# A change to a kernel

A Trainium2 kernel in raw Bass. Each change is traced through the code before it is run; then its result is given, and at the end why.

## The inputs

From the reference program:

~~~python
kernel_name = 'mk_perceiver_d2_seqx_r4_7bca7f'
~~~

The reference program's inputs, by name, type and shape:

~~~text
x: float32 [1, 128, 256]
ctx_1024: float32 [1, 12544, 256]
L0_xattn_wq: float32 [256, 1024]
L0_xattn_wk: float32 [256, 1024]
L0_xattn_wv: float32 [256, 256]
L0_attn_Wq: float32 [256, 256]
L0_attn_Wk: float32 [64, 256]
L0_attn_Wv: float32 [64, 256]
L0_attn_Wo: float32 [256, 256]
L0_ffn_w1_w: float32 [1024, 256]
L0_ffn_w1_s: float32 [1024]
L0_ffn_w2_w: float32 [1024, 256]
L0_ffn_w2_s: float32 [1024]
L0_ffn_h1_w: float32 [1024, 1024]
L0_ffn_h1_s: float32 [1024]
L0_ffn_h2_w: float32 [1024, 1024]
L0_ffn_h2_s: float32 [1024]
L0_ffn_w3_w: float32 [256, 1024]
L0_ffn_w3_s: float32 [256]
L1_xattn_w_sim: float32 [768]
L1_xattn_b_sim: float32 [1]
L1_xattn_W_qv: float32 [1024, 256]
L1_xattn_b_qv: float32 [256]
L1_attn_Q: float32 [16, 64, 256]
L1_attn_K: float32 [16, 64, 256]
L1_attn_V: float32 [16, 64, 256]
L1_attn_O: float32 [256, 1024]
L1_ffn_router_w: float32 [256, 16]
L1_ffn_expert_bias: float32 [16]
L1_ffn_shared_w1: float32 [1, 256, 1024]
L1_ffn_shared_b1: float32 [1, 1024]
L1_ffn_shared_w2: float32 [1, 1024, 256]
L1_ffn_shared_b2: float32 [1, 256]
L1_ffn_routed_w1: float32 [16, 256, 1024]
L1_ffn_routed_b1: float32 [16, 1024]
L1_ffn_routed_w2: float32 [16, 1024, 256]
L1_ffn_routed_b2: float32 [16, 256]
~~~

## The kernel

This version passes the check below. Parts that the changes do not touch are left out, as marked.

~~~python
from contextlib import ExitStack
import concourse.bass as bass
from concourse import mybir
import numpy as np
F32 = mybir.dt.float32
F32R = mybir.dt.float32r
ALU = mybir.AluOpType
ACT = mybir.ActivationFunctionType
AX = mybir.AxisListType
P = 128
D = 256
DK = D // P
EPS = 1e-5
BANK = 512
KIB = 1024
N_KEYS = 12544
CHUNK_TILES = 4
CHUNK = CHUNK_TILES * P
TAIL_TILES = (N_KEYS // P) % CHUNK_TILES
TAIL = TAIL_TILES * P
N_FULL = N_KEYS // CHUNK
X0_HEADS, X0_DK = 16, 64
X0_DV = D // X0_HEADS
X0_WIDTH = X0_HEADS * X0_DK
PAIRS = X0_HEADS // 2
QUADS = X0_HEADS // 4
BLOCKS = CHUNK // 32
A0_HEADS, A0_KV, A0_DH = 16, 4, 16
G4 = A0_HEADS // A0_KV
HID = 1024
HB = HID // P
A1_HEADS, A1_DH = 16, 64
E = 16
SLOTS = 4
RING = 6
W = D + 1
TOP, LOW = slice(0, 64), slice(64, P)
class Counts:
    def __init__(self):
        self.n = {}
    def __call__(self, name, by=1):
        self.n[name] = self.n.get(name, 0) + by
        return self.n[name]
    def restart(self, eng, s, *names):
        for name in names:
            awaited = self.n.pop(name, 0)
            if awaited:
                eng.sem_inc(s[name], -awaited)
class Semaphores(dict):
    def __init__(self, nc, stack):
        super().__init__()
        self.nc, self.stack = nc, stack
    def __missing__(self, name):
        self[name] = self.stack.enter_context(self.nc.semaphore(name))
        return self[name]
class Memory:
    def __init__(self, nc, stack):
        self.nc = nc
        self.at = (nc.sbuf_base + 127) // 128 * 128
        self.ps = stack.enter_context(nc.psum_tensor("ps", [P, 8, BANK], F32))
    def new(self, name, shape, dt=F32):
        n = 4
        for d in shape:
            n *= d
        t = self.nc.alloc_sbuf_tensor_at(name, [P] + list(shape), dt, offset=self.at)
        self.at += (n + 31) // 32 * 32
        return t
    def bank(self, b):
        return self.ps[:, b, :]
def along(ap, n):
    return ap.unsqueeze(ap.ndim).to_broadcast(list(ap.shape) + [n])
def place(nc, stack):
    m = Memory(nc, stack)
# ... lines 74 to 93 left out
    m.scale = m.new("f_scale", [4 * HB])
    first = base + 15 * KIB
    m.at = first
    m.keys = [m.new(f"keys{i}", [PAIRS, CHUNK]) for i in range(2)]
    m.qT = m.new("qT", [PAIRS, P])
    m.wk_hi = m.new("wk_hi", [DK, X0_WIDTH], F32R)
# ... lines 100 to 110 left out
    m.negm = [m.new(f"negm{i}", [QUADS, 4]) for i in range(2)]
    m.negc = m.new("negc", [STEPS, 2])
    m.dm = m.new("dm", [QUADS, 4])
    m.alpha = [m.new(f"alpha{i}", [QUADS, 4]) for i in range(2)]
# ... lines 115 to 127 left out
    m.wq = m.new("x0_wq", [DK, X0_WIDTH])
    m.at = first
    m.w1T = m.new("f_w1T", [DK, HID])
    m.w2T = m.new("f_w2T", [DK, HID])
# ... lines 132 to 159 left out
    m.g = m.new("x1_g", [D])
    m.scratch = m.new("x1_scratch", [D])
    m.const = m.new("x1_const", [1])
    m.gT_hi = m.new("gT_hi", [DK, P], F32R)
    m.gT_lo = m.new("gT_lo", [DK, P], F32R)
    m.c1_hi = [m.new(f"c1T_hi{i}", [DK, CHUNK], F32R) for i in range(2)]
    m.c1_lo = [m.new(f"c1T_lo{i}", [DK, CHUNK], F32R) for i in range(2)]
    m.pr = [m.new(f"x1_pr{i}", [CHUNK]) for i in range(2)]
    m.prT = [m.new(f"x1_prT{i}", [CHUNK]) for i in range(2)]
    m.negc1 = m.new("x1_negc", [RING])
    m.negm1 = m.new("x1_negm", [RING])
    m.alpha1 = m.new("x1_alpha", [RING])
    m.acc1 = m.new("x1_acc", [W])
    m.hat = m.new("x1_hat", [D])
    m.eh = m.new("x1_eh", [D])
    m.eb = m.new("x1_eb", [D])
    m.small = m.new("x1_small", [8])
    m.row = m.new("x1_row", [P])
    m.spread = m.new("x1_weights", [P])
    m.featT = m.new("x1_featT", [3 * DK, P])
    m.y1 = m.new("x1_y", [D])
    m.sh_w1 = m.new("m_shared_w1", [DK, HID])
    m.sh_w2 = m.new("m_shared_w2", [HB, D])
    assert m.at <= mid + 64 * KIB
    m.at = mid
    m.a1_q = m.new("a1_q", [HB, P])
    m.a1_kbd = m.new("a1_kbd", [HB, 2, P])
    m.a1_v = m.new("a1_v", [HID])
    m.a1_e = m.new("a1_e", [A1_HEADS, P])
    m.a1_max = m.new("a1_max", [A1_HEADS])
    m.a1_sum = m.new("a1_sum", [A1_HEADS])
    m.a1_pT = m.new("a1_pT", [A1_HEADS, P])
    m.a1_zT = m.new("a1_zT", [HB, P])
    m.at = temps
    w1, w2 = [], []
    for i in range(2):
        w1.append(m.new(f"m_w1_{i}", [DK, HID]))
        w2.append(m.new(f"m_w2_{i}", [HB, D]))
    m.rw = m.new("m_router", [DK, E])
    m.eb_ = m.new("m_bias", [E])
    m.b1T = m.new("m_b1T", [E * HB])
    m.sb1T = m.new("m_sb1T", [HB])
    m.b2 = m.new("m_b2", [D])
    m.sb2 = m.new("m_sb2", [D])
    m.lg = [m.new(f"m_lg{i}", [E]) for i in range(2)]
    m.top = [m.new(f"m_top{i}", [1]) for i in range(2)]
    m.eq = [m.new(f"m_eq{i}", [E]) for i in range(2)]
    m.cand = [m.new(f"m_cand{i}", [E]) for i in range(2)]
    m.first = [m.new(f"m_first{i}", [1]) for i in range(2)]
    m.hot = [m.new(f"m_hot{i}", [E]) for i in range(2)]
    m.pick = m.new("m_pick", [8])
    m.comb1 = m.new("m_comb1", [E])
    m.comb = m.new("m_comb", [E])
    m.at = mid + 64 * KIB
    for i in range(2, SLOTS):
        w1.append(m.new(f"m_w1_{i}", [DK, HID]))
        w2.append(m.new(f"m_w2_{i}", [HB, D]))
    m.w1, m.w2 = w1, w2
    m.at = base
    m.hid = [m.new(f"m_hid{i}", [HB, P]) for i in range(2)]
    m.accs = [m.new(f"m_acc{i}", [D]) for i in range(2)]
    m.combT = m.new("m_combT", [P])
    return m
def layer_norm_tensor(pe, m, s, n, bank):
    pe.wait_ge(s["xn_ready"], n("xn_ready"))
    for k in range(DK):
        t = pe.transpose(m.bank(bank)[:, k * P:(k + 1) * P], m.xn[:, k * P:(k + 1) * P], m.ident[:, :])
    t.then_inc(s["xnT_full"], 1)
def layer_norm_scalar(act, m, s, n, bank):
    act.wait_ge(s["xnT_full"], n("xnT_full"))
    act.copy(m.xnT[:, :, :], m.bank(bank)[:, 0:D].rearrange("p (k c) -> p k c", c=P)).then_inc(s["xnT_ready"], 1)
def layer_norm_vector(dv, m, s, n, x):
    dv.bn_stats(m.stat[:, 0:6], x).then_inc(s["dve"], 1)
    dv.wait_ge(s["dve"], n("dve"))
    dv.bn_aggr(m.mv[:, :], m.stat[:, 0:6]).then_inc(s["dve"], 1)
    dv.wait_ge(s["dve"], n("dve"))
    dv.tensor_scalar(m.mv[:, 1:2], m.mv[:, 1:2], EPS, None, ALU.add).then_inc(s["var_ready"], 1)
    dv.wait_ge(s["rstd_ready"], n("rstd_ready"))
    dv.tensor_scalar(m.xn[:, :], x, m.mv[:, 0:1], m.rstd[:, 0:1],
                     ALU.subtract, ALU.mult).then_inc(s["xn_ready"], 1)
def layer_norm_pool(gp, m, s, n):
    gp.wait_ge(s["var_ready"], n("var_ready"))
    gp.tensor_tensor(m.rstd[:, :], m.mv[:, 1:2], m.minus_half[:, :], ALU.pow).then_inc(s["rstd_ready"], 1)
def constants_pool(gp, m, s, n):
    gp.memset(m.ident[:, :], 0.0)
    gp.memset(m.mask4[:, :], 1.0)
    gp.memset(m.minus_half[:, :], -0.5)
    gp.memset(m.mask2[:, :], 1.0)
    gp.memset(m.ones[:, :], 1.0).then_inc(s["pool"], 1)
    gp.wait_ge(s["pool"], n("pool"))
    gp.affine_select(out=m.ident[:, :], in_=m.ident[:, :], compare_op=ALU.not_equal, fill=1.0,
                     base=0, pattern=[[-1, P]], channel_multiplier=1).then_inc(s["ident"], 1)
    gp.affine_select(out=m.mask4[:, :], in_=m.mask4[:, :], compare_op=ALU.is_ge, fill=0.0,
                     base=0, pattern=[[-32, 4]], channel_multiplier=1)
    gp.affine_select(out=m.mask2[:, :], in_=m.mask2[:, :], compare_op=ALU.is_ge, fill=0.0,
                     base=0, pattern=[[-64, 2]], channel_multiplier=1).then_inc(s["pool"], 1)
    gp.wait_ge(s["pool"], n("pool"))
    gp.affine_select(out=m.mask4[:, :], in_=m.mask4[:, :], compare_op=ALU.is_ge, fill=0.0,
                     base=31, pattern=[[32, 4]], channel_multiplier=-1)
    gp.affine_select(out=m.mask2[:, :], in_=m.mask2[:, :], compare_op=ALU.is_ge, fill=0.0,
                     base=63, pattern=[[64, 2]], channel_multiplier=-1)
    gp.iota(m.pos[:, :], pattern=[[1, E]], base=0, channel_multiplier=0, allow_small_or_imprecise_dtypes=True)
    gp.iota(m.pos99[:, :], pattern=[[1, E]], base=99, channel_multiplier=0,
            allow_small_or_imprecise_dtypes=True).then_inc(s["consts"], 1)
STEPS, GROUPS, TERMS = 8, 10, 6
TURN_STEPS, SPLIT_STEPS = (0, 1), (4, 5)
KEEP_STEPS = ((), (), (0,), (1, 2), (3,), (4,), (5,), (6, 7))
def step_after(slot, t, nt, ahead):
    if t < STEPS - 1:
        return slot, t + 1, nt
    return (1 - slot, 0, CHUNK_TILES) if ahead else None
def per_head(t, u):
    return along(t[:, 2 * u:2 * u + 2, :].rearrange("p v b -> p b v"), X0_DV)
def xattn0_tensor(pe, m, s, n):
    def key_term(slot, p, nt, bank, i):
        k, term = divmod(i, 3)
        w = (m.wk_hi, m.wk_hi, m.wk_lo)[term]
        c = (m.c_hi, m.c_lo, m.c_hi)[term][slot]
        return pe.matmul(m.bank(bank)[:, 0:nt * P], w[:, k, p * P:(p + 1) * P], c[:, k, 0:nt * P],
                         start=(i == 0), stop=(i == TERMS - 1))
    def value_term(slot, half, nt, i):
        k, term = divmod(i, 3)
        w = (m.wv_hi, m.wv_hi, m.wv_lo)[term]
        c = (m.c_hi, m.c_lo, m.c_hi)[term][slot]
        return pe.matmul(m.bank(4 + half)[:, 0:nt * P], w[:, k, half * P:(half + 1) * P], c[:, k, 0:nt * P],
                         start=(i == 0), stop=(i == TERMS - 1))
    def queries(half):
        pe.wait_ge(s[f"wq{half}"], 16)
        for i in range(4):
            p = 4 * half + i
            for k in range(DK):
                t = pe.matmul(m.bank(half)[:, i * P:(i + 1) * P], m.wq[:, k, p * P:(p + 1) * P], m.xnT[:, k, :],
                              start=(k == 0), stop=(k == DK - 1))
        t.then_inc(s["q_full"], 1)
    def scores(slot, t, nt):
        group, qs = t // 4, slice(t % 4 * 32, t % 4 * 32 + 32)
        for j in range(4):
            for odd, rows in enumerate((TOP, LOW)):
                i = pe.matmul(m.ps[32 * j:32 * (j + 1), 2 * (t % 2) + odd, 0:nt * P], m.qT[rows, 4 * group + j, qs],
                              m.keys[slot][rows, 4 * group + j, 0:nt * P], start=True, stop=True,
                              skip_group_check=True)
        i.then_inc(s["scores_full"], 1)
    def weighted(slot, blocks, last):
        for b in blocks:
            for c in range(QUADS):
                for two, rows in enumerate((TOP, LOW)):
                    i = pe.matmul(m.ps[32 * c:32 * (c + 1), 6 + two, 0:P], m.vals[slot][rows, b, c, :],
                                  m.probsT[slot][rows, c, b, :], start=(b == 0), stop=(b == last),
                                  skip_group_check=True)
            if b == last:
                i.then_inc(s["out_full"], 1)
    def products(slot, t, nt, ahead):
        for x in range(GROUPS * TERMS * t // STEPS, GROUPS * TERMS * (t + 1) // STEPS):
            g, i = divmod(x, TERMS)
            if g < 2:
                if i == 0:
                    pe.wait_ge(s["k_kept"], n("k_kept"))
                done = value_term(slot, g, nt, i)
                if i == TERMS - 1:
                    done.then_inc(s["v_full"], 1)
                continue
            if g < 4 and i == 0:
                pe.wait_ge(s["v_kept"], n("v_kept"))
                pe.sem_inc(s["vals_turned"], 1)
            if ahead:
                if g == 2 and i == 0:
                    pe.wait_ge(s["ctx_split"], n("ctx_split", 2))
                    if ahead > 1:
                        pe.sem_inc(s["raw_free"], 1)
                if g >= 4 and i == 0:
                    pe.wait_ge(s["k_kept"], n("k_kept"))
                done = key_term(1 - slot, g - 2, CHUNK_TILES, 4 + g % 2, i)
                if i == TERMS - 1:
                    done.then_inc(s["k_full"], 1)
    def chunk(slot, nt, nt_before, ahead):
        for t in range(STEPS):
            after = step_after(slot, t, nt, ahead)
            if after:
                if nt_before or t:
                    pe.wait_ge(s["scores_read"], n("scores_read"))
                scores(*after)
            products(slot, t, nt, ahead)
            if nt_before:
                if t == 0:
                    pe.wait_ge(s["probs_turned"], n("probs_turned"))
                    pe.wait_ge(s["vals_ready"], n("vals_ready"))
                    if nt_before == CHUNK_TILES:
                        pe.wait_ge(s["out_kept"], n("out_kept"))
                        pe.sem_inc(s["out_turned"], 1)
                each = 4 * nt_before // STEPS
                weighted(1 - slot, range(each * t, each * (t + 1)), 4 * nt_before - 1)
    pe.wait_ge(s["ident"], 1)
    layer_norm_tensor(pe, m, s, n, 3)
    pe.wait_ge(s["xnT_ready"], n("xnT_ready"))
    pe.wait_ge(s["ctx_split"], n("ctx_split", 2))
    pe.sem_inc(s["raw_free"], 1)
    for half in range(2):
        queries(half)
        pe.wait_ge(s["wk_split"], n("wk_split"))
        for p in range(4 * half, 4 * half + 4):
            if p >= 2:
                pe.wait_ge(s["k_kept"], n("k_kept"))
            for i in range(TERMS):
                done = key_term(0, p, TAIL_TILES, 4 + p % 2, i)
            done.then_inc(s["k_full"], 1)
    pe.wait_ge(s["wv_split"], n("wv_split"))
    pe.wait_ge(s["q_ready"], n("q_ready", 2))
    scores(0, 0, TAIL_TILES)
    chunk(0, TAIL_TILES, 0, 2)
    chunk(1, CHUNK_TILES, TAIL_TILES, 2)
    looped = ("scores_read", "k_kept", "v_kept", "probs_turned", "vals_ready", "out_kept", "ctx_split")
    n.restart(pe, s, *looped)
    with pe.Fori(0, (N_FULL - 4) // 2):
        chunk(0, CHUNK_TILES, CHUNK_TILES, 2)
        chunk(1, CHUNK_TILES, CHUNK_TILES, 2)
        n.restart(pe, s, *looped)
    chunk(0, CHUNK_TILES, CHUNK_TILES, 2)
    chunk(1, CHUNK_TILES, CHUNK_TILES, 1)
    chunk(0, CHUNK_TILES, CHUNK_TILES, 0)
    pe.wait_ge(s["probs_turned"], n("probs_turned"))
    pe.wait_ge(s["vals_ready"], n("vals_ready"))
    pe.sem_inc(s["x0_read"], 1)
    pe.wait_ge(s["out_kept"], n("out_kept"))
    pe.sem_inc(s["out_turned"], 1)
    weighted(0, range(BLOCKS), BLOCKS - 1)
    pe.wait_ge(s["out_kept"], n("out_kept"))
    pe.sem_inc(s["out_turned"], 1)
def xattn0_scalar(act, m, s, n):
    def split_context(slot, k, nt):
        if k == 0:
            act.wait_ge(s[f"raw{slot}"], n(f"raw{slot}", 16))
        act.copy(m.c_hi[slot][:, k, 0:nt * P], m.raw[slot][:, k, 0:nt * P]).then_inc(s["ctx_hi"], 1)
    def keep_keys(slot, p, nt):
        act.wait_ge(s["k_full"], n("k_full"))
        act.copy(m.keys[slot][:, p, 0:nt * P], m.bank(4 + p % 2)[:, 0:nt * P]).then_inc(s["k_kept"], 1)
    def keep_queries(half):
        act.wait_ge(s["q_full"], n("q_full"))
        act.mul(m.qT[:, 4 * half:4 * half + 4, :], m.bank(half).rearrange("p (h c) -> p h c", c=P),
                float(X0_DK) ** -0.5).then_inc(s["q_ready"], 1)
    def exponentials(slot, t, nt):
        act.wait_ge(s["max_ready"], n("max_ready"))
        for odd in range(2):
            i = act.activation(m.probs[t % 2][:, odd, 0:nt * P], m.ps[:, 2 * (t % 2) + odd, 0:nt * P], ACT.Exp,
                               bias=m.negm[slot][:, 2 * (t // 4) + odd, t % 4:t % 4 + 1], scale=1.0,
                               accum_out=m.sums[slot][:, 2 * (t // 4) + odd, t % 4:t % 4 + 1])
        i.then_inc(s["probs_ready"], 1)
        act.drain().then_inc(s["scores_read"], 1)
    def chunk(slot, nt, ahead):
        for t in range(STEPS):
            exponentials(slot, t, nt)
            if t == STEPS - 1:
                act.activation(m.alpha[slot][:, :, :], m.dm[:, :, :], ACT.Exp).then_inc(s["alpha_ready"], 1)
            if ahead:
                for p in KEEP_STEPS[t]:
                    keep_keys(1 - slot, p, CHUNK_TILES)
            if ahead > 1 and t in SPLIT_STEPS:
                split_context(slot, SPLIT_STEPS.index(t), CHUNK_TILES)
    for k in range(DK):
        split_context(0, k, TAIL_TILES)
    act.wait_ge(s["wk0"], 16)
    act.copy(m.wk_hi[:, :, 0:BANK], m.wk[:, :, 0:BANK]).then_inc(s["wk_hi"], 1)
    layer_norm_scalar(act, m, s, n, 3)
    act.wait_ge(s["wk1"], 16)
    act.copy(m.wk_hi[:, :, BANK:2 * BANK], m.wk[:, :, BANK:2 * BANK]).then_inc(s["wk_hi"], 1)
    for half in range(2):
        keep_queries(half)
        for p in range(4 * half, 4 * half + 4):
            keep_keys(0, p, TAIL_TILES)
        if half == 0:
            act.wait_ge(s["wv"], 16)
            act.copy(m.wv_hi[:, :, :], m.wv[:, :, :]).then_inc(s["wv_hi"], 1)
    for k in range(DK):
        split_context(1, k, CHUNK_TILES)
    chunk(0, TAIL_TILES, 2)
    chunk(1, CHUNK_TILES, 2)
    looped = ("raw0", "raw1", "k_full", "max_ready")
    n.restart(act, s, *looped)
    with act.Fori(0, (N_FULL - 4) // 2):
        chunk(0, CHUNK_TILES, 2)
        chunk(1, CHUNK_TILES, 2)
        n.restart(act, s, *looped)
    chunk(0, CHUNK_TILES, 2)
    chunk(1, CHUNK_TILES, 1)
    chunk(0, CHUNK_TILES, 0)
def xattn0_vector(dv, m, s, n):
    def maxima(slot, t, nt):
        dv.wait_ge(s["scores_full"], n("scores_full"))
        dv.tensor_reduce(m.negc[:, t, :], m.ps[:, 2 * (t % 2):2 * (t % 2) + 2, 0:nt * P],
                         AX.X, ALU.max).then_inc(s["dve"], 1)
        dv.wait_ge(s["dve"], n("dve"))
        cs = slice(2 * (t // 4), 2 * (t // 4) + 2)
        new = dv.scalar_tensor_tensor(out=m.negm[slot][:, cs, t % 4], in0=m.negc[:, t, :], scalar=-1.0,
                                      in1=m.negm[1 - slot][:, cs, t % 4], op0=ALU.mult, op1=ALU.min)
        if t == STEPS - 1:
            new.then_inc(s["dve"], 1)
            dv.wait_ge(s["dve"], n("dve"))
            new = dv.tensor_tensor(m.dm[:, :, :], m.negm[slot][:, :, :], m.negm[1 - slot][:, :, :], ALU.subtract)
        new.then_inc(s["max_ready"], 1)
    def turn_probabilities(slot, t, nt):
        dv.wait_ge(s["probs_ready"], n("probs_ready"))
        cs = slice(2 * (t // 4), 2 * (t // 4) + 2)
        i = dv.transpose(m.probsT[slot][:, cs, 0:4 * nt, t % 4 * 32:t % 4 * 32 + 32],
                         m.probs[t % 2][:, :, 0:nt * P].rearrange("p c (b k) -> p c b k", k=32))
        if t == STEPS - 1:
            i.then_inc(s["probs_turned"], 1)
    def turn_values(slot, half, nt):
        dv.wait_ge(s["v_full"], n("v_full"))
        dv.transpose(m.vals_t[slot][:, 0:4 * nt, 2 * half:2 * half + 2, :],
                     m.bank(4 + half)[:, 0:nt * P].rearrange("p (b c d) -> p b c d", c=2, d=X0_DV)
                     ).then_inc(s["v_kept"], 1)
    def turn_out():
        dv.wait_ge(s["out_full"], n("out_full"))
        dv.transpose(m.out_t[:, :, :, :],
                     m.ps[:, 6:8, 0:P].rearrange("p j (b d) -> p j b d", d=32)).then_inc(s["out_kept"], 1)
    def chunk(slot, nt, order, ahead):
        for t in range(STEPS):
            if t == 0 and order >= 2:
                if order >= 3:
                    dv.wait_ge(s["acc_added"], n("acc_added"))
                turn_out()
            after = step_after(slot, t, nt, ahead)
            if after:
                if t == STEPS - 1 and order >= 1:
                    dv.wait_ge(s["rescaled"], n("rescaled"))
                maxima(*after)
            turn_probabilities(slot, t, nt)
            if t in TURN_STEPS:
                turn_values(slot, TURN_STEPS.index(t), nt)
    dv.wait_ge(s["x"], 16)
    layer_norm_vector(dv, m, s, n, m.x[0][:, :])
    for half in range(2):
        cols = slice(half * BANK, (half + 1) * BANK)
        dv.wait_ge(s["wk_hi"], n("wk_hi"))
        dv.tensor_tensor(m.wk_lo[:, :, cols], m.wk[:, :, cols], m.wk_hi[:, :, cols],
                         ALU.subtract).then_inc(s["wk_split"], 1)
    dv.wait_ge(s["wv_hi"], n("wv_hi"))
    dv.tensor_tensor(m.wv_lo[:, :, :], m.wv[:, :, :], m.wv_hi[:, :, :], ALU.subtract).then_inc(s["wv_split"], 1)
    dv.wait_ge(s["x0_init"], 1)
    maxima(0, 0, TAIL_TILES)
    chunk(0, TAIL_TILES, 0, 2)
    chunk(1, CHUNK_TILES, 1, 2)
    chunk(0, CHUNK_TILES, 2, 2)
    chunk(1, CHUNK_TILES, 3, 2)
    looped = ("scores_full", "dve", "probs_ready", "v_full", "out_full", "acc_added", "rescaled")
    n.restart(dv, s, *looped)
    with dv.Fori(0, (N_FULL - 6) // 2):
        chunk(0, CHUNK_TILES, 3, 2)
        chunk(1, CHUNK_TILES, 3, 2)
        n.restart(dv, s, *looped)
    chunk(0, CHUNK_TILES, 3, 2)
    chunk(1, CHUNK_TILES, 3, 1)
    chunk(0, CHUNK_TILES, 3, 0)
    dv.wait_ge(s["rescaled"], n("rescaled"))
    dv.wait_ge(s["acc_added"], n("acc_added"))
    turn_out()
    dv.wait_ge(s["rescaled"], n("rescaled"))
    dv.reciprocal(m.den[:, :, :], m.den[:, :, :]).then_inc(s["den_ready"], 1)
    dv.wait_ge(s["acc_added"], n("acc_added"))
    turn_out()
    dv.wait_ge(s["den_placed"], 256)
    dv.wait_ge(s["acc_added"], n("acc_added"))
    for u in range(2):
        t = dv.tensor_tensor(m.y0[:, :, u, :, :], m.acc[:, u, :, :, :], per_head(m.denT, u), ALU.mult)
    t.then_inc(s["y_ready"], 1)
    dv.wait_ge(s["y_placed"], 256)
    dv.tensor_tensor(m.x[1][:, :], m.x[0][:, :], m.yx[:, :], ALU.add).then_inc(s["dve"], 1)
    dv.wait_ge(s["dve"], n("dve"))
def xattn0_pool_init(gp, m, s, n):
    gp.memset(m.negm[1][:, :, :], 3e38)
    gp.memset(m.den[:, :, :], 0.0)
    gp.memset(m.side[:, :], 0.0)
    gp.memset(m.acc[:, :, :, :, :], 0.0).then_inc(s["pool"], 1)
    gp.wait_ge(s["pool"], n("pool"))
    for j in range(4):
        gp.memset(m.side[32 * j:32 * (j + 1), j % 2:j % 2 + 1], 1.0).then_inc(s["pool"], 1)
    gp.wait_ge(s["pool"], n("pool", 4))
    gp.sem_inc(s["x0_init"], 1)
def xattn0_pool(gp, m, s, n):
    def split_context(slot, k, nt):
        gp.wait_ge(s["ctx_hi"], n("ctx_hi"))
        gp.tensor_tensor(m.c_lo[slot][:, k, 0:nt * P], m.raw[slot][:, k, 0:nt * P], m.c_hi[slot][:, k, 0:nt * P],
                         ALU.subtract).then_inc(s["ctx_split"], 1)
    def add_out():
        gp.wait_ge(s["out_turned"], n("out_turned"))
        gp.tensor_tensor(m.acc[:, :, :, :, :].rearrange("p u b v d -> p (u b v d)"),
                         m.acc[:, :, :, :, :].rearrange("p u b v d -> p (u b v d)"),
                         m.out_t[:, :, :, :].rearrange("p u b e -> p (u b e)"), ALU.add).then_inc(s["pool"], 1)
        gp.wait_ge(s["pool"], n("pool"))
        gp.sem_inc(s["acc_added"], 1)
    def rescale(slot):
        gp.wait_ge(s[f"alpha_placed{slot}"], n(f"alpha_placed{slot}", 256))
        gp.tensor_tensor(m.den[:, :, :], m.den[:, :, :], m.alpha[slot][:, :, :], ALU.mult).then_inc(s["pool"], 1)
        for u in range(2):
            gp.tensor_tensor(m.acc[:, u, :, :, :], m.acc[:, u, :, :, :], per_head(m.alphaT[slot], u),
                             ALU.mult).then_inc(s["pool"], 1)
        gp.wait_ge(s["pool"], n("pool", 3))
        gp.tensor_tensor(m.den[:, :, :], m.den[:, :, :], m.sums[slot][:, :, :], ALU.add).then_inc(s["pool"], 1)
        gp.wait_ge(s["pool"], n("pool"))
        gp.sem_inc(s["rescaled"], 1)
    def set_aside(slot, nt):
        for half in range(2):
            cs = slice(2 * half, 2 * half + 2)
            gp.wait_ge(s["vals_turned"], n("vals_turned"))
            for side in range(2):
                t = gp.tensor_scalar(m.vals[slot][:, 0:4 * nt, cs, side * X0_DV:(side + 1) * X0_DV],
                                     m.vals_t[slot][:, 0:4 * nt, cs, :], m.side[:, side:side + 1], None, ALU.mult)
        t.then_inc(s["vals_ready"], 1)
    def chunk(slot, nt, order, ahead):
        if order >= 2:
            add_out()
        if order >= 1:
            rescale(1 - slot)
        set_aside(slot, nt)
        if ahead > 1:
            for k in range(DK):
                split_context(slot, k, CHUNK_TILES)
    for k in range(DK):
        split_context(0, k, TAIL_TILES)
    for k in range(DK):
        split_context(1, k, CHUNK_TILES)
    chunk(0, TAIL_TILES, 0, 2)
    chunk(1, CHUNK_TILES, 1, 2)
    chunk(0, CHUNK_TILES, 2, 2)
    chunk(1, CHUNK_TILES, 2, 2)
    looped = ("ctx_hi", "alpha_placed0", "alpha_placed1", "pool", "out_turned", "vals_turned")
    n.restart(gp, s, *looped)
    with gp.Fori(0, (N_FULL - 6) // 2):
        chunk(0, CHUNK_TILES, 2, 2)
        chunk(1, CHUNK_TILES, 2, 2)
# ... lines 589 to 595 left out
def place_by_head(sp, dst, src, signal):
    for j in range(4):
        for c in range(QUADS):
            sp.dma_start(dst[32 * c:32 * (c + 1), j, :], src[32 * j:32 * (j + 1), c, :]).then_inc(signal, 16)
def outputs_sync(sp, m, s):
    sp.wait_ge(s["den_ready"], 1)
    place_by_head(sp, m.denT, m.den, s["den_placed"])
    sp.wait_ge(s["y_ready"], 1)
    cols = m.yx[:, :].rearrange("p (g j o d) -> p g j o d", g=2, j=4, o=2)
    for c in range(QUADS):
        for b in range(4):
            sp.dma_start(cols[32 * b:32 * (b + 1), c // 2, :, c % 2, :],
                         m.y0[32 * c:32 * (c + 1), b, :, :, :].rearrange("p u v d -> p (u v) d")).then_inc(s["y_placed"], 16)
def xattn0_sync(sp, m, s, n, a):
# ... lines 610 to 626 left out
    def chunk(slot, src):
        if src is not None:
            sp.wait_ge(s["raw_free"], n("raw_free"))
            sp.dma_start(m.raw[1 - slot][:, :, :], src).then_inc(s[f"raw{1 - slot}"], 16)
        sp.wait_ge(s["alpha_ready"], n("alpha_ready"))
        place_by_head(sp, m.alphaT[slot], m.alpha[slot], s[f"alpha_placed{slot}"])
    chunk(0, full[2])
    chunk(1, full[3])
    n.restart(sp, s, "raw_free", "alpha_ready")
    with sp.Fori(0, (N_FULL - 4) // 2) as i:
        chunk(0, full[i * 2 + 4])
        chunk(1, full[i * 2 + 5])
        n.restart(sp, s, "raw_free", "alpha_ready")
    for slot in (0, 1, 0):
        chunk(slot, None)
def xattn0_scalar_loads(act, m, s, a):
    wk = a["x0_wk"].rearrange("(k p) n -> p k n", p=P)
    for half in range(2):
        cols = slice(half * BANK, (half + 1) * BANK)
        act.dma_start(m.wk[:, :, cols], wk[:, :, cols]).then_inc(s[f"wk{half}"], 16)
    act.dma_start(m.wv[:, :, :], a["x0_wv"].rearrange("(k p) n -> p k n", p=P)).then_inc(s["wv"], 16)
def attn0_tensor(pe, m, s, n):
# ... lines 649 to 661 left out
    for g in range(A0_KV):
        pe.wait_ge(s["a_k_ready"], g + 1)
        pe.matmul(m.bank(g), m.a0_qT[:, g, :], m.a0_kbd[:, g, :, :],
                  start=True, stop=True).then_inc(s["a_scores_full"], 1)
    for g in range(A0_KV):
        pe.wait_ge(s["a_e_ready"], g + 1)
# ... lines 668 to 673 left out
    for g in range(A0_KV):
        pe.wait_ge(s["a_pT_kept"], g + 1)
        for j in range(G4):
            t = pe.matmul(m.bank(7)[32 * j:32 * (j + 1), g * P:(g + 1) * P], m.a0_v[:, 32 * g:32 * (g + 1)],
                          m.a0_pT[:, g * G4 + j, :], start=True, stop=True, skip_group_check=True)
    t.then_inc(s["a_o_full"], 1)
    pe.wait_ge(s["a_o_ready"], 1)
# ... lines 681 to 690 left out
    def keep_turned(g):
        act.wait_ge(s["a_pT_full"], g + 1)
        act.copy(m.a0_pT[:, g * G4:(g + 1) * G4, :],
                 m.bank(5 + g % 2).rearrange("p (j c) -> p j c", c=P)).then_inc(s["a_pT_kept"], 1)
# ... lines 695 to 712 left out
    def shifted(g):
        hs = slice(g * G4, (g + 1) * G4)
        src = m.bank(g).rearrange("p (j c) -> p j c", c=P)
        dv.wait_ge(s["a_scores_full"], g + 1)
        dv.tensor_reduce(m.a0_max[:, hs], src, AX.X, ALU.max).then_inc(s["dve"], 1)
        dv.wait_ge(s["dve"], n("dve"))
        dv.tensor_tensor(m.a0_e[:, hs, :], src, along(m.a0_max[:, hs], P),
                         ALU.subtract).then_inc(s["a_shifted"], 1)
# ... lines 721 to 735 left out
def ffn0_tensor(pe, m, s, n):
# ... lines 737 to 752 left out
    for layer, (w, src) in enumerate(((m.h1T, m.hT[0]), (m.h2T, m.hT[1]))):
        if layer:
            pe.wait_ge(s["f_h2"], 16)
        for o in range(HB):
            for k in range(HB):
                if layer and o == 0:
                    pe.wait_ge(s["f_g_ready"], k + 1)
                t = pe.matmul(m.bank(4 + 2 * layer % 4 + o // 4)[:, o % 4 * P:(o % 4 + 1) * P],
# ... lines 761 to 816 left out
def load_rows(sp, m, s, a, c):
    nt = TAIL_TILES if c == 0 else CHUNK_TILES
    start = 0 if c == 0 else TAIL + (c - 1) * CHUNK
    turned = a["ctxT"].rearrange("(k p) c -> p k c", p=P)[:, :, start:start + nt * P]
    sp.dma_start(m.ctx_two[c % RING][:, :, 0:nt * P], turned).then_inc(s[f"turned{c % RING}"], 16)
    sp.dma_start(m.ctx_one[c % RING][:, 0:nt, 0:D],
                 a["ctx"][start:start + nt * P, :].rearrange("(t p) d -> p t d", p=P)).then_inc(s[f"rows{c % RING}"], 16)
def xattn1_tensor(pe, m, s, n):
    tiles = lambda c: TAIL_TILES if c == 0 else CHUNK_TILES
    def score(c):
        cols = slice(0, tiles(c) * P)
        pe.wait_ge(s["x1_split0"], c + 1)
        pe.wait_ge(s["x1_split1"], c + 1)
        dst = m.bank(c % 2)[:, cols]
        for k in range(DK):
            pe.matmul(dst, m.gT_hi[:, k, :], m.c1_hi[c % 2][:, k, cols], start=(k == 0), stop=False)
            pe.matmul(dst, m.gT_hi[:, k, :], m.c1_lo[c % 2][:, k, cols], start=False, stop=False)
            t = pe.matmul(dst, m.gT_lo[:, k, :], m.c1_hi[c % 2][:, k, cols], start=False, stop=(k == DK - 1))
        t.then_inc(s["x1_scores_full"], 1)
    def sums(c):
        pe.wait_ge(s["x1_prT_kept"], c + 1)
        if c >= 2:
            pe.wait_ge(s["x1_out_kept"], c - 1)
        pe.wait_ge(s[f"rows{c % RING}"], 16 * (c // RING + 1))
        for t in range(tiles(c)):
            i = pe.matmul(m.bank(3 + c % 2)[:, 0:W], m.prT[c % 2][:, t * P:(t + 1) * P], m.ctx_one[c % RING][:, t, :],
                          start=(t == 0), stop=(t == tiles(c) - 1))
        i.then_inc(s["x1_out_full"], 1)
    def turn_probabilities(c):
        pe.wait_ge(s["x1_pr_ready"], c + 1)
        for t in range(tiles(c)):
            i = pe.transpose(m.bank(2)[:, t * P:(t + 1) * P], m.pr[c % 2][:, t * P:(t + 1) * P], m.ident[:, :])
            if t == 0 and c >= 1:
                i.then_inc(s["rows_free"], 1)
        i.then_inc(s["x1_prT_full"], 1)
# ... lines 852 to 859 left out
    score(0)
    for c in range(N_FULL + 1):
        if c + 1 <= N_FULL:
            score(c + 1)
        if c >= 1:
            sums(c - 1)
        turn_probabilities(c)
    sums(N_FULL)
    pe.wait_ge(s["x1_top_ready"], 1)
    pe.transpose(m.bank(0)[0:1, 0:P], m.small[:, 1:2], m.ident[:, :]).then_inc(s["x1_row_full"], 1)
    pe.wait_ge(s["x1_max_ready"], 1)
    pe.matmul(m.bank(1)[:, 0:1], m.ones[0:1, :], m.row[0:1, 0:1], start=True, stop=True).then_inc(s["x1_spread_full"], 1)
    pe.wait_ge(s["x1_weights_ready"], 1)
    pe.matmul(m.bank(0)[:, 0:D], m.spread[:, :], m.xn[:, :], start=True, stop=True)
    pe.matmul(m.bank(0)[:, D:W], m.spread[:, :], m.ones[:, 0:1], start=True, stop=True,
              skip_group_check=True).then_inc(s["x1_bar_full"], 1)
    for i, f in enumerate((m.hat, m.eh, m.eb)):
        if i == 2:
# ... lines 878 to 884 left out
    for k in range(DK):
        pe.matmul(m.bank(2)[:, 0:D], m.xnT[:, k, :], m.wqv[:, k, :], start=(k == 0), stop=False)
    pe.wait_ge(s["x1_feat_ready"], 2)
    for k in range(3 * DK):
        t = pe.matmul(m.bank(2)[:, 0:D], m.featT[:, k, :], m.wqv[:, DK + k, :], start=False, stop=(k == 3 * DK - 1))
    t.then_inc(s["x1_y_full"], 1)
def xattn1_scalar(act, m, s, n):
    tiles = lambda c: TAIL_TILES if c == 0 else CHUNK_TILES
    def high(c):
        cols = slice(0, tiles(c) * P)
        act.wait_ge(s[f"turned{c % RING}"], 16 * (c // RING + 1))
        act.copy(m.c1_hi[c % 2][:, 0, cols], m.ctx_two[c % RING][:, 0, cols]).then_inc(s["x1_hi0"], 1)
        act.copy(m.c1_hi[c % 2][:, 1, cols], m.ctx_two[c % RING][:, 1, cols]).then_inc(s["x1_hi1"], 1)
    def probabilities(c):
        cols, new, old = slice(0, tiles(c) * P), c % RING, (c - 1) % RING
        act.wait_ge(s["x1_max_kept"], c + 1)
        act.activation(m.pr[c % 2][:, cols], m.bank(c % 2)[:, cols], ACT.Exp,
                       bias=m.negm1[:, new:new + 1], scale=1.0).then_inc(s["x1_pr_ready"], 1)
        act.activation(m.alpha1[:, new:new + 1], m.negm1[:, old:old + 1], ACT.Exp,
                       bias=m.negm1[:, new:new + 1], scale=-1.0).then_inc(s["x1_alpha_ready"], 1)
    def keep_turned(c):
        cols = slice(0, tiles(c) * P)
        act.wait_ge(s["x1_prT_full"], c + 1)
        act.copy(m.prT[c % 2][:, cols], m.bank(2)[:, cols]).then_inc(s["x1_prT_kept"], 1)
# ... lines 909 to 913 left out
    probabilities(0)
    for c in range(N_FULL + 1):
        if c + 2 <= N_FULL:
            high(c + 2)
        if c + 1 <= N_FULL:
            probabilities(c + 1)
        keep_turned(c)
# ... lines 921 to 928 left out
def xattn1_vector(dv, m, s, n):
    tiles = lambda c: TAIL_TILES if c == 0 else CHUNK_TILES
    def low(c):
        cols = slice(0, tiles(c) * P)
        dv.wait_ge(s["x1_hi0"], c + 1)
        dv.tensor_tensor(m.c1_lo[c % 2][:, 0, cols], m.ctx_two[c % RING][:, 0, cols], m.c1_hi[c % 2][:, 0, cols],
                         ALU.subtract).then_inc(s["x1_split0"], 1)
    def maximum(c):
        new, old = c % RING, (c - 1) % RING
        dv.wait_ge(s["x1_scores_full"], c + 1)
        dv.tensor_reduce(m.negc1[:, new:new + 1], m.bank(c % 2)[:, 0:tiles(c) * P],
                         AX.X, ALU.max).then_inc(s["dve"], 1)
        dv.wait_ge(s["dve"], n("dve"))
        dv.scalar_tensor_tensor(out=m.negm1[:, new:new + 1], in0=m.negc1[:, new:new + 1], scalar=-1.0,
                                in1=m.negm1[:, old:old + 1], op0=ALU.mult,
                                op1=ALU.min).then_inc(s["x1_max_kept"], 1)
    def add_sums(c):
        new = c % RING
        dv.wait_ge(s["x1_alpha_ready"], c + 1)
        if c:
            dv.wait_ge(s["x1_out_kept"], c)
        dv.wait_ge(s["x1_out_full"], c + 1)
        dv.scalar_tensor_tensor(out=m.acc1[:, :], in0=m.acc1[:, :], scalar=m.alpha1[:, new:new + 1],
                                in1=m.bank(3 + c % 2)[:, 0:W], op0=ALU.mult,
                                op1=ALU.add).then_inc(s["x1_out_kept"], 1)
# ... lines 954 to 971 left out
    low(1)
    for c in range(N_FULL + 1):
        if c + 2 <= N_FULL:
            low(c + 2)
        if c + 1 <= N_FULL:
            maximum(c + 1)
        if c >= 1:
            add_sums(c - 1)
    add_sums(N_FULL)
    dv.wait_ge(s["x1_out_kept"], N_FULL + 1)
    fin = N_FULL % RING
    dv.reciprocal(m.small[:, 0:1], m.acc1[:, D:W]).then_inc(s["dve"], 1)
    dv.wait_ge(s["dve"], n("dve"))
    dv.tensor_tensor(m.small[:, 1:2], m.const[:, :], m.negm1[:, fin:fin + 1],
                     ALU.subtract).then_inc(s["x1_top_ready"], 1)
    dv.tensor_scalar(m.hat[:, :], m.acc1[:, 0:D], m.small[:, 0:1], None, ALU.mult).then_inc(s["dve"], 1)
    dv.wait_ge(s["dve"], n("dve"))
    dv.tensor_tensor(m.eh[:, :], m.xn[:, :], m.hat[:, :], ALU.mult).then_inc(s["dve"], 1)
# ... lines 990 to 992 left out
    dv.wait_ge(s["x1_spread_full"], 1)
    dv.tensor_scalar(m.small[:, 2:3], m.bank(1)[:, 0:1], -1.0, None, ALU.mult).then_inc(s["x1_shift_ready"], 1)
    dv.wait_ge(s["x1_batt_ready"], 1)
    dv.tensor_scalar(m.spread[:, :], m.ones[:, :], m.small[:, 3:4], None, ALU.mult).then_inc(s["x1_weights_ready"], 1)
    dv.wait_ge(s["x1_bar_full"], 1)
    dv.reciprocal(m.small[:, 4:5], m.bank(0)[:, D:W]).then_inc(s["dve"], 1)
# ... lines 999 to 1007 left out
def xattn1_pool(gp, m, s, n):
# ... lines 1009 to 1014 left out
    layer_norm_pool(gp, m, s, n)
    for c in range(N_FULL + 1):
        cols = slice(0, (TAIL_TILES if c == 0 else CHUNK_TILES) * P)
        gp.wait_ge(s["x1_hi1"], c + 1)
        gp.tensor_tensor(m.c1_lo[c % 2][:, 1, cols], m.ctx_two[c % RING][:, 1, cols], m.c1_hi[c % 2][:, 1, cols],
                         ALU.subtract).then_inc(s["x1_split1"], 1)
def layer1_sync(sp, m, s, n, a):
    w1 = a["m_w1"].rearrange("e (k p) n -> e p k n", p=P)
    w2 = a["m_w2"].rearrange("e (b p) n -> e p b n", p=P)
    def load_expert(e):
        sp.dma_start(m.w1[e % SLOTS][:, :, :], w1[e]).then_inc(s[f"expert{e % SLOTS}"], 16)
        sp.dma_start(m.w2[e % SLOTS][:, :, :], w2[e]).then_inc(s[f"expert{e % SLOTS}"], 16)
# ... lines 1027 to 1029 left out
    sp.dma_start(m.a1_oT[:, :, :], a["a1_oT"].rearrange("(k p) n -> p k n", p=P)).then_inc(s["a1_weights"], 16)
    for c in range(RING, N_FULL + 1):
        sp.wait_ge(s["rows_free"], c - RING + 1)
        load_rows(sp, m, s, a, c)
# ... lines 1034 to 1049 left out
def attn1_tensor(pe, m, s, n):
# ... lines 1051 to 1062 left out
    for o in range(HB):
# ... lines 1064 to 1066 left out
        t = pe.matmul(m.bank(4 + o // 2)[:, o % 2 * 2 * P:(o % 2 + 1) * 2 * P], m.a1_q[:, o, :], m.a1_kbd[:, o, :, :],
                      start=True, stop=True)
        if o % 2:
            t.then_inc(s["a_scores_full"], 1)
# ... lines 1071 to 1075 left out
    def outputs(half):
        for o in range(4 * half, 4 * half + 4):
            pe.wait_ge(s["a_pT_kept"], A0_KV + o // 2 + 1)
            for j in range(2):
                h = 2 * o + j
                t = pe.matmul(m.bank(half)[64 * j:64 * (j + 1), o % 4 * P:(o % 4 + 1) * P],
                              m.a1_v[:, h * A1_DH:(h + 1) * A1_DH], m.a1_pT[:, h, :], start=True, stop=True,
                              skip_group_check=True)
        t.then_inc(s["a_o_full"], 1)
    for g in range(4):
# ... lines 1086 to 1112 left out
    def keep_turned(g):
        act.wait_ge(s["a_pT_full"], A0_KV + g + 1)
        act.copy(m.a1_pT[:, 4 * g:4 * g + 4, :],
                 m.bank(2 + g % 2).rearrange("p (j c) -> p j c", c=P)).then_inc(s["a_pT_kept"], 1)
# ... lines 1117 to 1128 left out
def attn1_pool(gp, m, s, n):
    for g in range(4):
        hs = slice(4 * g, 4 * g + 4)
        gp.wait_ge(s["a1_s_kept"], g + 1)
        gp.affine_select(out=m.a1_e[:, hs, :], in_=m.a1_e[:, hs, :], compare_op=ALU.is_ge, fill=-1e10, base=0,
                         pattern=[[0, 4], [-1, P]], channel_multiplier=1).then_inc(s["a1_masked"], 1)
def attn1_vector(dv, m, s, n):
    layer_norm_vector(dv, m, s, n, m.x[0][:, :])
    for half in range(2):
        dv.wait_ge(s["a_k_full"], half + 2)
        for j in range(2):
            t = dv.tensor_scalar(m.a1_kbd[:, half * 4:half * 4 + 4, j, :],
                                 m.bank(2 * half + 1).rearrange("p (g c) -> p g c", c=P),
                                 m.mask2[:, j:j + 1], None, ALU.mult)
        t.then_inc(s["a_k_ready"], 1)
    def shifted(g):
        hs = slice(4 * g, 4 * g + 4)
        dv.wait_ge(s["a1_masked"], g + 1)
        dv.tensor_reduce(m.a1_max[:, hs], m.a1_e[:, hs, :], AX.X, ALU.max).then_inc(s["dve"], 1)
        dv.wait_ge(s["dve"], n("dve"))
        dv.tensor_tensor(m.a1_e[:, hs, :], m.a1_e[:, hs, :], along(m.a1_max[:, hs], P),
                         ALU.subtract).then_inc(s["a_shifted"], 1)
# ... lines 1151 to 1166 left out
def moe_tensor(pe, m, s, n):
# ... lines 1168 to 1173 left out
    def up(c, w1):
        for half, sem in enumerate(("m_up0_full", "m_up1_full")):
            for i in range(4):
                o = half * 4 + i
                for k in range(DK):
                    t = pe.matmul(m.bank(2 * (c % 2) + half)[:, i * P:(i + 1) * P], w1[:, k, o * P:(o + 1) * P],
                                  m.xnT[:, k, :], start=(k == 0), stop=(k == DK - 1))
                if c >= 3 and o == 0:
                    t.then_inc(s["expert_free"], 1)
            t.then_inc(s[sem], 1)
    def down(c, w2):
        pe.wait_ge(s["m_h0_ready"], c + 1)
        pe.wait_ge(s["m_h1_ready"], c + 1)
        if c >= 2:
            pe.wait_ge(s["m_y_kept"], c - 1)
        for o in range(HB):
            t = pe.matmul(m.bank(4 + c % 2)[:, 0:D], m.hid[c % 2][:, o, :], w2[:, o, :],
                          start=(o == 0), stop=(o == HB - 1))
        t.then_inc(s["m_y_full"], 1)
# ... lines 1193 to 1199 left out
    pe.wait_ge(s["m_combT_ready"], 1)
    pe.matmul(m.bank(7)[:, 0:D], m.combT[0:E, :], m.b2[0:E, :], start=True, stop=True).then_inc(s["m_b2_full"], 1)
    for c in range(1, E):
        slot = c % SLOTS
# ... lines 1204 to 1207 left out
def moe_scalar(act, m, s, n):
    layer_norm_scalar(act, m, s, n, 6)
    def hidden(c):
        act.wait_ge(s["m_up0_full"], c + 1)
        for i in range(4):
            bias = m.sb1T[:, i:i + 1] if c == 0 else m.b1T[:, (c - 1) * HB + i:(c - 1) * HB + i + 1]
            t = act.activation(m.hid[c % 2][:, i, :], m.bank(2 * (c % 2))[:, i * P:(i + 1) * P], ACT.Relu,
                               bias=bias, scale=1.0)
        t.then_inc(s["m_h0_ready"], 1)
# ... lines 1217 to 1225 left out
def moe_vector(dv, m, s, n):
# ... lines 1227 to 1231 left out
    for i in range(2):
        dv.tensor_reduce(m.top[i][:, :], m.lg[i][:, :], AX.X, ALU.max).then_inc(s["dve"], 1)
        dv.wait_ge(s["dve"], n("dve"))
        dv.tensor_scalar(m.eq[i][:, :], m.lg[i][:, :], m.top[i][:, 0:1], None, ALU.is_equal).then_inc(s["dve"], 1)
        dv.wait_ge(s["dve"], n("dve"))
        dv.scalar_tensor_tensor(out=m.cand[i][:, :], in0=m.eq[i][:, :], scalar=-99.0, in1=m.pos99[:, :],
                                op0=ALU.mult, op1=ALU.add).then_inc(s["dve"], 1)
        dv.wait_ge(s["dve"], n("dve"))
        dv.tensor_reduce(m.first[i][:, :], m.cand[i][:, :], AX.X, ALU.min).then_inc(s["dve"], 1)
        dv.wait_ge(s["dve"], n("dve"))
        dv.tensor_scalar(m.hot[i][:, :], m.pos[:, :], m.first[i][:, 0:1], None, ALU.is_equal).then_inc(s["dve"], 1)
        dv.wait_ge(s["dve"], n("dve"))
        if i == 0:
# ... lines 1245 to 1249 left out
    def hidden(c):
        dv.wait_ge(s["m_up1_full"], c + 1)
        for i in range(4):
            o = 4 + i
            bias = m.sb1T[:, o:o + 1] if c == 0 else m.b1T[:, (c - 1) * HB + o:(c - 1) * HB + o + 1]
            t = dv.tensor_scalar(m.hid[c % 2][:, o, :], m.bank(2 * (c % 2) + 1)[:, i * P:(i + 1) * P],
                                 bias, 0.0, ALU.add, ALU.max)
        t.then_inc(s["m_h1_ready"], 1)
    dv.wait_ge(s["m_e2_ready"], 1)
    dv.tensor_scalar(sm, e2, 1.0, None, ALU.add).then_inc(s["dve"], 1)
    dv.wait_ge(s["dve"], n("dve"))
    dv.reciprocal(r, sm).then_inc(s["dve"], 1)
    dv.wait_ge(s["dve"], n("dve"))
    dv.tensor_tensor(w2, e2, r, ALU.mult).then_inc(s["dve"], 1)
    dv.wait_ge(s["dve"], n("dve"))
    dv.tensor_scalar(m.comb1[:, :], m.hot[0][:, :], r, None, ALU.mult).then_inc(s["dve"], 1)
    dv.wait_ge(s["dve"], n("dve"))
    dv.scalar_tensor_tensor(out=m.comb[:, :], in0=m.hot[1][:, :], scalar=w2, in1=m.comb1[:, :],
# ... lines 1268 to 1288 left out
def moe_pool(gp, m, s, n):
    gp.wait_ge(s["a1_done"], 1)
    gp.wait_ge(s["m_small"], 96)
    gp.tensor_tensor(m.accs[0][:, :], m.x[1][:, :], m.sb2[:, :], ALU.add).then_inc(s["m_acc_ready"], 1)
def build(nc, a, out):
    stack = ExitStack()
    m = place(nc, stack)
    s = Semaphores(nc, stack)
    with nc.Block() as block:
        @block.tensor
        def tensor_program(pe):
            n = Counts()
            xattn0_tensor(pe, m, s, n)
            attn0_tensor(pe, m, s, n)
            ffn0_tensor(pe, m, s, n)
            xattn1_tensor(pe, m, s, n)
            attn1_tensor(pe, m, s, n)
            moe_tensor(pe, m, s, n)
        @block.scalar
        def scalar_program(act):
            n = Counts()
            xattn0_scalar_loads(act, m, s, a)
            xattn0_scalar(act, m, s, n)
            attn0_scalar(act, m, s, n)
            ffn0_scalar(act, m, s, n)
            xattn1_scalar(act, m, s, n)
            attn1_scalar(act, m, s, n)
            moe_scalar(act, m, s, n)
        @block.vector
        def vector_program(dv):
            n = Counts()
            xattn0_vector(dv, m, s, n)
            dv.sem_inc(s["x0_added"], 1)
            attn0_vector(dv, m, s, n)
            ffn0_vector(dv, m, s, n)
            xattn1_vector(dv, m, s, n)
            dv.sem_inc(s["x1_done"], 1)
            attn1_vector(dv, m, s, n)
            moe_vector(dv, m, s, n)
# ... lines 1328 to 1342 left out
        def sync_program(sp):
            n = Counts()
            xattn0_sync(sp, m, s, n, a)
            layer0_sync(sp, m, s, n, a)
            layer1_sync(sp, m, s, n, a)
            sp.wait_ge(s["out_ready"], 1)
            sp.dma_start(out.rearrange("b s d -> (b s) d"), m.x[0][:, :]).then_inc(s["stored"], 16)
            sp.wait_ge(s["stored"], 16)
    stack.close()
def laid_out(v):
    f = lambda name: np.asarray(v[name])
    def padded(w, heads, copies=1):
        w = w.reshape(heads, 1, A0_DH, D).repeat(copies, axis=1)
        return np.pad(w, ((0, 0), (0, 0), (0, 32 - A0_DH), (0, 0))).reshape(heads * copies * 32, D)
    scales = [f(f"L0_ffn_{x}_s").reshape(HB, P) for x in ("w1", "w2", "h1", "h2")]
    return {
        "x": f("x")[0],
        "ctx": f("ctx_1024")[0],
# ... lines 1361 to 1394 left out
def kernel(**inputs):
    import concourse.bacc as bacc
    from concourse.bass_utils import run_bass_kernel_spmd
    nc = bacc.Bacc("TRN2", target_bir_lowering=False, num_devices=1)
    arrays, args = {}, {}
    for name, v in laid_out(inputs).items():
        v = np.ascontiguousarray(v)
        arrays[f"in_{name}"] = v
        args[name] = nc.dram_tensor(f"in_{name}", v.shape, mybir.dt.from_np(v.dtype), kind="ExternalInput").ap()
    out = nc.dram_tensor("out_0", (1, P, D), F32, kind="ExternalOutput").ap()
    build(nc, args, out)
    return run_bass_kernel_spmd(nc, [arrays], core_ids=[0]).results[0]["out_0"]
~~~

## The check

Each version is built for the chip and then run in the instruction-level simulator with its race detector on. The run must end, and the outputs must be finite and agree with the reference within bounds. A version can fail by a data race, a semaphore race, a deadlock, NaN or inf, wrong values, a read of memory that it has not written, or a refusal by the build. The simulator fills memory that was never written with NaN and refuses most reads of bytes that still belong to an earlier tile.

## Change 1, to the kernel above

~~~diff
--- before.py
+++ after.py
@@ -262,12 +262,12 @@
     gp.iota(m.pos99[:, :], pattern=[[1, E]], base=99, channel_multiplier=0,
             allow_small_or_imprecise_dtypes=True).then_inc(s["consts"], 1)
 STEPS, GROUPS, TERMS = 8, 10, 6
-TURN_STEPS, SPLIT_STEPS = (0, 1), (4, 5)
-KEEP_STEPS = ((), (), (0,), (1, 2), (3,), (4,), (5,), (6, 7))
-def step_after(slot, t, nt, ahead):
-    if t < STEPS - 1:
-        return slot, t + 1, nt
-    return (1 - slot, 0, CHUNK_TILES) if ahead else None
+TURN_STEPS, SPLIT_STEPS, SUM_STEP = (1, 2), (5, 7), 1
+KEEP_BETWEEN, KEEP_AFTER = {0: 5, 4: 0, 6: 3}, {1: (6, 7), 5: (1, 2), 7: (4,)}
+def step_after(slot, t, nt, ahead, by=1):
+    if t + by < STEPS:
+        return slot, t + by, nt
+    return (1 - slot, t + by - STEPS, CHUNK_TILES) if ahead else None
 def per_head(t, u):
     return along(t[:, 2 * u:2 * u + 2, :].rearrange("p v b -> p b v"), X0_DV)
 def xattn0_tensor(pe, m, s, n):
@@ -332,13 +332,14 @@
                 if i == TERMS - 1:
                     done.then_inc(s["k_full"], 1)
     def chunk(slot, nt, nt_before, ahead):
-        for t in range(STEPS):
-            after = step_after(slot, t, nt, ahead)
-            if after:
-                if nt_before or t:
+        for t in range(0, STEPS, 2):
+            for u in (t, t + 1):
+                after = step_after(slot, u, nt, ahead, 2)
+                if after:
                     pe.wait_ge(s["scores_read"], n("scores_read"))
-                scores(*after)
-            products(slot, t, nt, ahead)
+                    scores(*after)
+            for u in (t, t + 1):
+                products(slot, u, nt, ahead)
             if nt_before:
                 if t == 0:
                     pe.wait_ge(s["probs_turned"], n("probs_turned"))
@@ -346,8 +347,7 @@
                     if nt_before == CHUNK_TILES:
                         pe.wait_ge(s["out_kept"], n("out_kept"))
                         pe.sem_inc(s["out_turned"], 1)
-                each = 4 * nt_before // STEPS
-                weighted(1 - slot, range(each * t, each * (t + 1)), 4 * nt_before - 1)
+                weighted(1 - slot, range(nt_before * (t // 2), nt_before * (t // 2 + 1)), 4 * nt_before - 1)
     pe.wait_ge(s["ident"], 1)
     layer_norm_tensor(pe, m, s, n, 3)
     pe.wait_ge(s["xnT_ready"], n("xnT_ready"))
@@ -364,7 +364,8 @@
             done.then_inc(s["k_full"], 1)
     pe.wait_ge(s["wv_split"], n("wv_split"))
     pe.wait_ge(s["q_ready"], n("q_ready", 2))
-    scores(0, 0, TAIL_TILES)
+    for t in range(2):
+        scores(0, t, TAIL_TILES)
     chunk(0, TAIL_TILES, 0, 2)
     chunk(1, CHUNK_TILES, TAIL_TILES, 2)
     looped = ("scores_read", "k_kept", "v_kept", "probs_turned", "vals_ready", "out_kept", "ctx_split")
@@ -396,22 +397,26 @@
         act.wait_ge(s["q_full"], n("q_full"))
         act.mul(m.qT[:, 4 * half:4 * half + 4, :], m.bank(half).rearrange("p (h c) -> p h c", c=P),
                 float(X0_DK) ** -0.5).then_inc(s["q_ready"], 1)
-    def exponentials(slot, t, nt):
+    def exponentials(slot, t, nt, between=None):
         act.wait_ge(s["max_ready"], n("max_ready"))
         for odd in range(2):
             i = act.activation(m.probs[t % 2][:, odd, 0:nt * P], m.ps[:, 2 * (t % 2) + odd, 0:nt * P], ACT.Exp,
                                bias=m.negm[slot][:, 2 * (t // 4) + odd, t % 4:t % 4 + 1], scale=1.0,
                                accum_out=m.sums[slot][:, 2 * (t // 4) + odd, t % 4:t % 4 + 1])
+            if odd == 0 and between:
+                keep_keys(*between, CHUNK_TILES)
         i.then_inc(s["probs_ready"], 1)
         act.drain().then_inc(s["scores_read"], 1)
-    def chunk(slot, nt, ahead):
+    def chunk(slot, nt, ahead, first=False):
         for t in range(STEPS):
-            exponentials(slot, t, nt)
+            keys = 1 - slot if t > 1 else slot
+            kept = not first if t < 2 else ahead
+            exponentials(slot, t, nt, (keys, KEEP_BETWEEN[t]) if kept and t in KEEP_BETWEEN else None)
             if t == STEPS - 1:
                 act.activation(m.alpha[slot][:, :, :], m.dm[:, :, :], ACT.Exp).then_inc(s["alpha_ready"], 1)
-            if ahead:
-                for p in KEEP_STEPS[t]:
-                    keep_keys(1 - slot, p, CHUNK_TILES)
+            if kept:
+                for p in KEEP_AFTER.get(t, ()):
+                    keep_keys(keys, p, CHUNK_TILES)
             if ahead > 1 and t in SPLIT_STEPS:
                 split_context(slot, SPLIT_STEPS.index(t), CHUNK_TILES)
     for k in range(DK):
@@ -430,7 +435,7 @@
             act.copy(m.wv_hi[:, :, :], m.wv[:, :, :]).then_inc(s["wv_hi"], 1)
     for k in range(DK):
         split_context(1, k, CHUNK_TILES)
-    chunk(0, TAIL_TILES, 2)
+    chunk(0, TAIL_TILES, 2, first=True)
     chunk(1, CHUNK_TILES, 2)
     looped = ("raw0", "raw1", "k_full", "max_ready")
     n.restart(act, s, *looped)
@@ -473,7 +478,7 @@
                      m.ps[:, 6:8, 0:P].rearrange("p j (b d) -> p j b d", d=32)).then_inc(s["out_kept"], 1)
     def chunk(slot, nt, order, ahead):
         for t in range(STEPS):
-            if t == 0 and order >= 2:
+            if t == SUM_STEP and order >= 2:
                 if order >= 3:
                     dv.wait_ge(s["acc_added"], n("acc_added"))
                 turn_out()
~~~

### Trace

1. Hunks in order.
 - Constants: `TURN_STEPS` becomes (1, 2), `SPLIT_STEPS` (5, 7), `SUM_STEP` 1; `KEEP_BETWEEN`/`KEEP_AFTER` replace `KEEP_STEPS`; `step_after` gains `by`.
 - Tensor `chunk`: steps go in pairs, scores two steps ahead (banks 0-3, `scores_read`), then products (banks 4, 5), then `weighted` (banks 6, 7, `vals`, `probsT`).
 - Tensor prologue: scores 0 and 1 both issued.
 - Scalar: a key copy may sit between the two exponentials; keys 5-7 are kept in the following chunk; the first chunk carries `first=True`.
 - Vector: `turn_out` moves from step 0 to `SUM_STEP` (`out_full`, `out_kept`, `acc_added`, `out_t`).

2. Score banks. Step t writes banks `2 * (t % 2) + odd`. The prologue fills banks 0-3 with steps 0 and 1; bank 3's layer-norm read is closed by `pe.wait_ge(s["xnT_ready"], ...)`, banks 0 and 1 by the `q_ready` wait of 2. Step 2 waits `scores_read` 1, step 3 waits 2, step 9 waits 8. So step t+2 overwrites its banks only after ScalarE's `drain` following step t. That step began after `max_ready`, so VectorE's maximum is finished too.

3. Restart counts. The two prologue chunks now await 16 `scores_read`, and 16 are subtracted; each loop trip awaits 16. For `k_full`, the prologue awaits 8 + 5 + 8 = 21, since keys 5-7 of chunk 2 are deferred; each loop trip awaits 16. The closing chunks keep 8, 8, then 3. ScalarE alone raises `scores_read` and TensorE alone raises `k_full`, and the subtraction is relative, so running ahead is preserved.

4. Are keys kept in order and in time? The order is p0 within step 4, p1 and p2 after 5, p3 within 6, p4 after 7, p5 within the next step 0, p6 and p7 after step 1: increasing, as bank `4 + p % 2` requires. Scores of next steps 0 and 1 need p0-p3. Products of pair (4, 5) cover x 30-44, and x 42 opens g7, whose `k_kept` wait stands for p3, before pair (6, 7) issues those scores. Step 4 needs p4-p7; it is issued in pair (2, 3), after g1's wait for p7 at x 6. `keys` selects `slot` for t < 2 and `1 - slot` afterwards, which is the right buffer.

5. Can the key waits form a cycle? In pair (6, 7), g9 awaits p5, copied inside the next chunk's step 0. That step needs its maximum, whose scores precede products in this pair, and key 5's `k_full`, raised at x 47 before g9 at x 54. The g8 wait for p4 is met after step 7, whose scores were issued one pair earlier. The cycle does not form.

6. Does pair 0 now block on something it should itself release? Its products cover x 0-14, so g2 waits `v_kept` for half 0 and `ctx_split`. VectorE gives half 0 at t = 1, after `turn_out`, maximum 2 and transpose 1. Scores 2 are already issued, and `out_full` came from the preceding chunk. `ctx_split` for chunk c+1 comes from GpSimd's chunk c-1, which needs only chunk c-1's `out_turned`. TensorE then reaches `out_kept` and `out_turned`; VectorE needs `rescaled` only at t = 7. No deadlock.

7. Context overwrite: ScalarE rewrites `c_hi[slot]` at t = 5. It has by then awaited `k_full` for p0-p2, while the last reader, g1, ends at x 11 ahead of those key products; a matmul stream completes in program order by the Trainium skill's TensorE page. Splitting at 5 and 7 is ordered.

8. Weighted ranges: with `nt_before` 4 the ranges are 0-3, 4-7, 8-11, 12-15; with 2 they are 0-1, 2-3, 4-5, 6-7. All blocks occur once and the last equals `4 * nt_before - 1`.

9. What did the old position of `turn_out` guard besides `out_t`? It held `dv.wait_ge(s["out_full"], ...)` ahead of `turn_probabilities(slot, 0, nt)`. Take chunk 1 (slot 1): TensorE runs `weighted(0, ...)`, reading `m.probsT[0][rows, c, b, :]`; its last pair reads blocks 6 and 7. VectorE's chunk 2 (slot 0) begins at t = 0 with maximum 1 and then `dv.transpose(m.probsT[slot][:, cs, 0:4 * nt, ...])`, writing `probsT[0]`, column groups 0 and 1, blocks 0-15, columns 0-31. Those are bytes the weighted matmuls read, since their operand takes all columns.

10. Does another wait order them? Maximum 1 of chunk 2 awaits `scores_full` of that step, raised in chunk 1's pair (6, 7) before products and `weighted`. The transpose awaits `probs_ready` of step 0. ScalarE's step 0 awaits `max_ready` and, between exponentials, `k_full` for key 5, raised at x 47. All of these precede g8, g9 and the last `weighted` on TensorE's stream. `rescaled`, awaited at VectorE's chunk 1 t = 7, stems from earlier work. The first wait naming completion of `weighted` is `out_full`, now at t = 1, after the write.

11. Could the overlap be real in time? TensorE's g9 waits for the same key 5 copy that ScalarE follows with its second exponential. After it TensorE still has six 512-column products and the last weighted matmuls, while VectorE needs only one exponential before transposing. A middle chunk repeats this with blocks 12-15, in either slot. The Trainium skill's overview says engines run in parallel and synchronise only through semaphores, so this is an unordered write against a read in SBUF.

12. Remaining places. `acc_added` before `turn_out` still guards `out_t`; `out_kept` before block 0 still guards banks 6 and 7. The final chunk with `ahead` 0 keeps only 5-7 and its later scores stop at step 7. `probs[t % 2]` is safe, as maximum t follows transpose t-2 on VectorE. The allocation of `probsT` is left out, but both accesses index it by the same slot.

13. Forecast: counts, banks and waits balance and no cycle appears. The moved `out_full` wait leaves `probsT[slot]` rewritten at step 0 with nothing ordering it after the previous chunk's last `weighted`. A data race should be reported first, from chunk 2 onward.

Verdict before the run: it fails with a data race (chance of passing: 6 in 100).

### Result

The version failed with a data race.

~~~text
RaceCondition: Single-core race (core 0)
WRITE(probsT0_88) without proper synchronization with prior op READ(probsT0_88) which is PE instruction #379, but this WRITE is only synchronized with PE instructions through #366.
Prior Instruction I-659 :  PE Matmult out=[dt.float32@ps_set+3072:[[4096, 32], [1, 128]]] in=[dt.float32@probsT0_88_set+768:[[8192, 64], [1, 128]], dt.float32@vals0_86_set+768:[[2048, 64], [1, 32]]] start_tensor_calc=False stop_tensor_calc=False tile_size=(64, 32) tile_position=(0, 0) 
Current Instruction I-4481 : DVE StreamTranspose wait:S[probs_ready]>=17 out=[dt.float32@probsT0_88_set:[[8192, 128], [128, 32], [1, 32]]] in=[dt.float32@probs0_82_set:[[1024, 128], [1, 1024]]] 
~~~

## Trying a fix

Trace steps 9 and 10 found it: `probs_ready` 17 is step 0 of the third chunk, and the READ at `probsT0` plus 768 is block 6 in TensorE's last `weighted` pair. The `out_full` wait must again precede that transpose; `turn_out` can stay at `SUM_STEP`.

~~~diff
--- before.py
+++ after.py
@@ -488,4 +488,6 @@
                     dv.wait_ge(s["rescaled"], n("rescaled"))
                 maxima(*after)
+            if t == 0 and order >= 2:
+                dv.wait_ge(s["out_full"], n("out_full", 0) + 1)
             turn_probabilities(slot, t, nt)
             if t in TURN_STEPS:
~~~

Step 0 now waits for the previous chunk's last weighted matmul before rewriting `probsT[slot]`. `n("out_full", 0) + 1` counts nothing, so `turn_out` awaits the same value and the restart still subtracts the same total. A cycle is the new risk, but `maxima` 1 stays ahead of the wait, and key 5's copy needs only maximum 0, issued in the chunk before. A second race hidden by the first remains possible, though none was found in the printed lines. Chance of passing: 88 in 100.

The patched version passed the check.

The run confirms the cure: with the extra wait the version passed, though it was not run on a chip. The move of `turn_out` is kept; given up is step 0's transpose overlapping the last `weighted` matmuls, and in `chunk` `turn_out`'s own wait is now redundant. The sentence before the run that "key 5's copy needs only maximum 0" is false: `keep_keys` also awaits `k_full`, which TensorE raises at x 47, ahead of the g9 wait, so no cycle follows.

## Why change 1 failed

A buffer may be rewritten only after a wait that covers its last read on another engine. That rests on the code and the message, with the Trainium skill's overview: engines run in parallel and are ordered only by semaphores. Before the change, `turn_out()` at `t == 0` awaited `out_full` ahead of the first transpose, and so also protected `probsT`. A chip could thus multiply overwritten probabilities (not run).

The trace in hindsight. Steps 9 and 10 decided it: they found the moved `out_full` wait and the read that it had protected. Step 6 overstates: that `ctx_split` "needs only chunk c-1's `out_turned`" is false. GpSimd's chunk first also runs `rescale` (`alpha_placed`) and `set_aside` (`vals_turned`), and each split waits `ctx_hi`. The counts of 16, 21 and 16 recount correctly, as do x 42, 47 and 54. The failing run settled that the race exists and left the no-deadlock findings of steps 5 and 6 open. The patched version ran to the end with the paired steps and the moved `turn_out` in place, which bears those findings out for it, with one wait more at step 0. Step 12 notes that the allocation of `probsT` is left out; the message confirms one shared buffer.

To carry over. When a helper holding a semaphore wait is moved later on an engine, list every read and write between its old and new place, and check whether that wait was also ordering them after another engine's accesses to the same buffers, and whether another wait still does.
